# A change to a kernel

A Trainium2 kernel in raw Bass. Each change is traced through the code before it is run; then its result is given, and at the end why.

## The inputs

From the reference program:

~~~python
kernel_name = 'mk_xattn_ffn_d1_seqx_r2_f4ff48'
~~~

The reference program's inputs, by name, type and shape:

~~~text
x: float32 [2, 1024, 512]
ctx_768: float32 [2, 2048, 384]
L0_xattn_ln1_g: float32 [512]
L0_xattn_ln1_b: float32 [512]
L0_xattn_ln2_g: float32 [384]
L0_xattn_ln2_b: float32 [384]
L0_xattn_Wq: float32 [512, 512]
L0_xattn_bq: float32 [512]
L0_xattn_Wk: float32 [384, 512]
L0_xattn_bk: float32 [512]
L0_xattn_Wv: float32 [384, 512]
L0_xattn_bv: float32 [512]
L0_xattn_Wo: float32 [512, 512]
L0_xattn_bo: float32 [512]
L0_ffn_q_node_w: float32 [15, 512]
L0_ffn_q_node_b: float32 [15]
L0_ffn_q_w1: float32 [16, 512, 64]
L0_ffn_q_b1: float32 [16, 64]
L0_ffn_q_w2: float32 [16, 64, 512]
L0_ffn_q_b2: float32 [16, 512]
L0_ffn_k_node_w: float32 [15, 512]
L0_ffn_k_node_b: float32 [15]
L0_ffn_k_w1: float32 [16, 512, 64]
L0_ffn_k_b1: float32 [16, 64]
L0_ffn_k_w2: float32 [16, 64, 512]
L0_ffn_k_b2: float32 [16, 512]
L0_ffn_v_node_w: float32 [15, 512]
L0_ffn_v_node_b: float32 [15]
L0_ffn_v_w1: float32 [16, 512, 64]
L0_ffn_v_b1: float32 [16, 64]
L0_ffn_v_w2: float32 [16, 64, 512]
L0_ffn_v_b2: float32 [16, 512]
~~~

## The kernel

This version passes the check below. Parts that the changes do not touch are left out, as marked.

~~~python
from contextlib import ExitStack
import numpy as np
import concourse.bass as bass
from concourse import mybir
F32 = mybir.dt.float32
F32R = mybir.dt.float32r
F16 = mybir.dt.float16
I32 = mybir.dt.int32
ALU = mybir.AluOpType
ACT = mybir.ActivationFunctionType
AX = mybir.AxisListType
ds = bass.ds
P = 128
BANK = 512
EPS = 1e-5
def build(nc, x, ctx, ln1_g, ln1_b, ln2_g, ln2_b, Wq, bq, Wk, bk, Wv, bv, Wo, bo, trees, out):
    B, SQ, D = x.shape
    SC, DC = ctx.shape[1:]
    E = Wq.shape[1]
    KD, KC, KE = D // P, DC // P, E // P
    TQ, TC = SQ // P, SC // P
    NT = B * TQ
    NODES, _ = trees[0]["node_w"].shape
    LEAVES, _, HID = trees[0]["w1"].shape
    F = len(trees)
    SLOT_TILES = NT + LEAVES - 1
# ... lines 27 to 40 left out
    scope = top
    def sb(name, shape, dt=F32):
        return scope.enter_context(nc.sbuf_tensor(name, shape, dt))
    def sem(name):
        return top.enter_context(nc.semaphore(name))
    with top:
        pS = top.enter_context(nc.psum_tensor("pS", [P, 4 * BANK], F32))
        pT = [top.enter_context(nc.psum_tensor(f"pT{i}", [P, BANK], F32)) for i in range(2)]
        pZ = top.enter_context(nc.psum_tensor("pZ", [P, BANK], F32))
        pE = top.enter_context(nc.psum_tensor("pE", [P, BANK], F32))
        def bank(i):
            return pS[:, i * BANK:(i + 1) * BANK]
        ident = sb("ident", [P, P])
        node_scores = sb("node_scores", [P, NT, F * NODES])
        scope = cross_scope = ExitStack()
# ... lines 56 to 82 left out
        scope = fold_scope = ExitStack()
# ... lines 84 to 96 left out
        scope = cross_scope
# ... lines 98 to 111 left out
        x_res = sb("x_res", [P, D])
        x_resb = sb("x_resb", [P, D])
        x_mid = sb("x_mid", [P, D])
        x_norm = sb("x_norm", [P, D])
        x_normT = sb("x_normT", [P, D])
        cross_scope.close()
        scope = top
        slot_index = sb("slot_index", [P, F * HI_PAD], I32)
# ... lines 120 to 140 stand in the diff
        hT = [sb(f"hT{i}", [P, P], F32R) for i in range(2)]
        hT_one = [sb(f"hT_one{i}", [P, P], F32R) for i in range(2)]
        y_slot = [sb(f"y_slot{i}", [P, D]) for i in range(2)]
        leaf_scope.close()
        scope = route_scope = ExitStack()
        below_route = sb("below_route", [P, set0_words])
# ... lines 147 to 151 left out
        before = sb("before", [P, P], F16)
        ones_h = sb("ones_h", [P, P], F16)
        n_leaf = sb("n_leaf", [P, F * LEAVES], I32)
        n_tiles_i = sb("n_tiles_i", [P, F * LEAVES], I32)
# ... lines 156 to 160 left out
        part_i = sb("part_i", [P, 2 * FT], I32)
# ... lines 162 to 173 left out
        scope = self_scope = ExitStack()
# ... lines 175 to 178 left out
        kv_index = [sb(f"kv_index{i}", [P, 1], I32) for i in range(3)]
        k_rows = sb("k_rows", [P, D])
        v_rows = sb("v_rows", [P, D])
        q_rows = sb("q_rows", [P, D])
# ... lines 183 to 273 left out
        onehots_ready = sem("onehots_ready")
        ranks_filled = sem("ranks_filled")
        split_ready = sem("split_ready")
        slots_filled = sem("slots_filled")
        tables_ready = sem("tables_ready")
# ... lines 279 to 296 stand in the diff
        hid_step = sem("hid_step")
        hid_ready = sem("hid_ready")
        h_turned = sem("h_turned")
        hT_ready = sem("hT_ready")
        hT_one_ready = sem("hT_one_ready")
        y_filled = sem("y_filled")
# ... lines 303 to 305 left out
        kv_index_ready = sem("kv_index_ready")
        k_in = sem("k_in")
        v_in = sem("v_in")
# ... lines 309 to 313 left out
        q_index_ready = sem("q_index_ready")
        sq_in = sem("sq_in")
# ... lines 316 to 330 left out
        passed = {nc.vector.engine: sem("vector_passed"), nc.gpsimd.engine: sem("gpsimd_passed")}
        def split_product(pe, dst, left, right, first=True, last=True):
            pe.matmul(dst, left[0], right[0], start=first, stop=False)
            pe.matmul(dst, left[0], right[1], start=False, stop=False)
            return pe.matmul(dst, left[1], right[0], start=False, stop=last)
        def at_least(engine, semaphore, value):
            if not (isinstance(value, int) and value <= 0):
                engine.wait_ge(semaphore, value)
        def wait_apart(engine, semaphore, value):
            engine.wait_ge(semaphore, value)
            if not isinstance(value, int):
                engine.sem_inc(passed[engine.engine], 1)
        def layer_norm(dve, dst, src, step, at, rooted, done):
            nc.vector.bn_stats(ln_stats[:, :], src).then_inc(step, 1)
            wait_apart(dve, step, at + 1)
            nc.vector.bn_aggr(ln_mv[:, :], ln_stats[:, :]).then_inc(step, 1)
            dve.wait_ge(step, at + 2)
            nc.vector.tensor_scalar(ln_var[:, :], ln_mv[:, 1:2], EPS, None, ALU.add).then_inc(step, 1)
            dve.wait_ge(rooted, done)
            return nc.vector.tensor_scalar(dst, src, ln_mv[:, 0:1], ln_rstd[:, 0:1], ALU.subtract, ALU.mult)
# ... lines 351 to 372 stand in the diff
        def _(sp):
            blocks = "(k p) n -> p k n"
            sp.dma_start(wq_raw[:, :, :], Wq.rearrange(blocks, p=P)).then_inc(wq_in, 16)
            sp.dma_start(wk_raw[:, :, :], Wk.rearrange(blocks, p=P)).then_inc(wk_in, 16)
            row = 0
            for src, k in vectors:
                sp.dma_start(vector_rows[row:row + k, :], src.rearrange("(k p) -> k p", p=P)).then_inc(cols_in, 16)
                row += k
            sp.dma_start(out_bias[:, :], bo.rearrange("(a n) -> a n", a=1).broadcast_to([P, D])).then_inc(cols_in, 16)
            for f, tree in enumerate(trees):
                own = slice(f * NODES, (f + 1) * NODES)
                sp.dma_start(node_raw[own, :], tree["node_w"]).then_inc(node_in, 16)
                sp.dma_start(node_bias[:, own], tree["node_b"].rearrange("(a n) -> a n", a=1).broadcast_to([P, NODES])
# ... lines 386 to 388 left out
            def context_in(b):
                c_in = [c_in0, c_in1]
                def load(t, slot):
                    at_least(sp, c_normed, t + (b * TC - 1))
                    sp.dma_start(c_raw[slot][:, :], ctx_rows[ds((t + b * TC) * P, P), :]).then_inc(c_in[slot], 16)
# ... lines 394 to 398 left out
            def query_in(b):
                x_in = [x_in0, x_in1]
                def load(t, slot):
                    at_least(sp, x_normed, t + (b * TQ - 1))
                    sp.dma_start(x_raw[slot][:, :], x_rows[ds((t + b * TQ) * P, P), :]).then_inc(x_in[slot], 16)
                load(0, 0)
                load(1, 1)
                with sp.Fori(1, TQ // 2) as i:
                    load(i * 2, 0)
                    load(i * 2 + 1, 1)
            def cross_tail(b):
# ... lines 410 to 412 left out
                with sp.Fori(b * TQ, (b + 1) * TQ) as n:
                    sp.dma_start(x_res[:, :], x_rows[ds(n * P, P), :]).then_inc(res_in, 16)
                    sp.wait_ge(mid_ready, n + 1)
                    sp.dma_start(mid_rows[ds(n * P, P), :], x_mid[:, :]).then_inc(mid_stored, 16)
                    sp.wait_ge(mid_normed, n + 1)
                    sp.dma_start(norm_rows[ds(n * P, P), :], x_norm[:, :]).then_inc(norm_stored, 16)
            for b in range(B):
# ... lines 420 to 426 stand in the diff
                    sp.wait_ge(nodes_ready, NT)
                    sp.wait_ge(norm_stored, 16 * NT)
                    sp.wait_ge(mid_stored, 16 * NT)
# ... lines 430 to 459 stand in the diff
                def store(j, slot):
                    sp.wait_ge(y_ready, j + (SLOT_TILES * f + 1))
                    sp.dma_start(slot_rows[f][ds(j * P, P), :], y_slot[slot][:, :]).then_inc(y_stored[slot], 16)
                if f + 1 < F:
# ... lines 464 to 480 stand in the diff
                sp.dma_start(mid_tile[:, :], mid_rows[ds(n * P, P), :]).then_inc(mid_in, 16)
                sp.wait_ge(out_ready, n + 1)
                sp.dma_start(out_rows[ds(n * P, P), :], out_tile[:, :]).then_inc(out_stored, 16)
            sp.wait_ge(out_stored, 16 * NT)
# ... lines 485 to 487 left out
        def _(pe):
            pe.wait_ge(ident_ready, 1)
            def turn_weights(raw, kin, dst_bank):
                for e in range(KE):
                    for k in range(kin):
                        last = pe.transpose(dst_bank(e)[:, k * P:(k + 1) * P], raw[:, k, e * P:(e + 1) * P], ident[:, :])
                    last.then_inc(wT_filled, 1)
            pe.wait_ge(wq_in, 16)
            turn_weights(wq_raw, KD, bank)
            pe.wait_ge(cols_in, 16 * (len(vectors) + 1))
            pe.transpose(pE[:, 0:NV], vector_rows[:, :], ident[0:NV, 0:NV]).then_inc(cols_filled, 1)
# ... lines 499 to 627 left out
                def step(n, front, back, tail):
                    for j in range(SBANKS):
                        if back:
                            turn_probs(n - 1, j)
                        if tail and j == 3:
                            project_out(n - 2)
                        if front:
                            score(n, j)
                        if tail and j == 0:
                            turn_z(n - 2)
                    for part in range(4):
                        if back:
                            weigh(n - 1, part)
                        if tail and part == 1:
                            turn_norm(n - 2)
                        if tail and part == 2:
                            score_nodes(n - 2)
# ... lines 645 to 656 left out
            for f in range(F):
                pe.wait_ge(onehots_ready, 1)
                oh = onehot_h[:, f * W:(f + 1) * W]
                for back in range(1, NT):
                    pe.matmul(bank(f)[:, back * LEAVES:W], ones_h[:, :], oh[:, 0:W - back * LEAVES],
                              start=back == 1, stop=False, skip_group_check=True)
                pe.matmul(bank(f)[:, 0:W], before[:, :], oh, start=False, stop=True, skip_group_check=True)
                for t in range(NT):
                    last = pe.matmul(pT[0][:, f * LEAVES:(f + 1) * LEAVES], ones_h[:, :],
                                     oh[:, t * LEAVES:(t + 1) * LEAVES], start=t == 0, stop=t == NT - 1)
            last.then_inc(ranks_filled, 1)
            for f in range(F):
                pe.wait_ge(split_ready, 1)
                for t in range(NT):
                    last = pe.matmul(pT[1][:, f * HI_PAD:(f + 1) * HI_PAD], lo_hot[:, f * NT + t, :],
                                     hi_tok[:, f * NT + t, :], start=t == 0, stop=t == NT - 1)
            last.then_inc(slots_filled, 1)
# ... lines 674 to 722 stand in the diff
                    pe.wait_ge(k_in, (t + (n0 + 1)) * 16)
                    at_least(pe, kT_ready, t + n0)
                    for k in range(KD):
                        last = pe.transpose(pE[:, k * P:(k + 1) * P], k_rows[:, k * P:(k + 1) * P], ident[:, :])
# ... lines 727 to 730 left out
                with pe.Fori(1, TQ) as t:
# ... lines 732 to 734 left out
                def turn_query(n):
                    pe.wait_ge(sq_in, (n + 1) * 16)
                    at_least(pe, sq_ready, n)
                    for k in range(KD):
                        last = pe.transpose(pE[:, k * P:(k + 1) * P], q_rows[:, k * P:(k + 1) * P], ident[:, :])
# ... lines 740 to 764 left out
                def step(n, front, back, more=True):
                    for j in range(KBANKS):
                        if back:
                            sturn(n - 1, j)
                        if front:
                            sscore(n, j)
                    if front and more:
                        turn_query(n + 1)
                    if back:
                        sweigh(n - 1)
# ... lines 775 to 782 left out
        def _(act):
            for e in range(KE):
                act.wait_ge(wT_filled, e + 1)
                nc.scalar.copy(wqT[:, e, :], bank(e)).then_inc(wqT_ready, 1)
            for e in range(KE):
                act.wait_ge(wT_filled, 2 * KE + e + 1)
                nc.scalar.copy(wvT[:, e, :], bank(e)[:, 0:DC]).then_inc(wvT_ready, 1)
            m_bank = (pT[0], pT[1], pZ, pT[0])
            for k in range(KD):
                act.wait_ge(M_filled, k + 1)
                nc.scalar.copy(M_full[:, k, :], m_bank[k][:, 0:DC]).then_inc(M_full_ready, 1)
            for c in range(KC):
                act.wait_ge(N_filled, c + 1)
                nc.scalar.copy(N_hi[:, c, :], bank(c)).then_inc(N_hi_ready, 1)
            act.wait_ge(M_gained, KD)
            nc.scalar.copy(M_hi[:, :, :], M_gain[:, :, :]).then_inc(M_hi_ready, 1)
            def context(b):
                if b:
                    act.wait_ge(z_filled, TQ * b)
                def split(t, slot):
                    act.wait_ge(c_normed, t + (TC * b + 1))
                    nc.scalar.copy(ctx_hi[:, ds(t, 1), :], c_norm[slot][:, :]).then_inc(c_hi_ready, 1)
# ... lines 805 to 824 left out
            def cross(b):
                n0 = b * TQ
                def probs_hi(n, j, first=False):
# ... lines 828 to 833 left out
                    nc.scalar.copy(PT_hi[:, j * BANK:(j + 1) * BANK], pT[j % 2][:, :]).then_inc(PT_hi_ready, 1)
                def exp(n):
                    act.wait_ge(max_ready, n + 1)
                    at_least(act, probs_turned, n * SBANKS)
                    nc.scalar.activation(probs[:, :], pS[:, 0:SC], ACT.Exp, bias=neg_max[:, 0:1], scale=CROSS_SCALE,
                                         accum_out=row_sum[:, ds(n, 1)]).then_inc(exp_ready, 1)
                def z_hi(e):
                    act.wait_ge(zT_ready, (e + 1) * KC)
                    nc.scalar.copy(zT_hi[:, :], zT[:, :]).then_inc(zT_hi_ready, 1)
                def norm_T(e):
                    act.wait_ge(n_turned, e + 1)
                    nc.scalar.copy(x_normT[:, :], pE[:, :]).then_inc(nT_ready, 1)
                def step(n, front, back, tail, first=False):
                    for j in range(SBANKS):
                        if back:
                            probs_hi(n - 1, j, first)
                        if tail and j == 1:
                            z_hi(n - 2)
                    if front:
                        exp(n)
                    if tail:
                        norm_T(n - 2)
                step(n0, True, False, False)
                step(n0 + 1, True, True, False, first=True)
                with act.Fori(n0 + 2, n0 + TQ) as n:
                    step(n, True, True, True)
                step(n0 + TQ, False, True, True)
                step(n0 + TQ + 1, False, False, True)
            for b in range(B):
# ... lines 863 to 899 stand in the diff
                    act.wait_ge(sk_turned, t + (n0 + 1))
                    nc.scalar.copy(kT_hi[b][:, :, ds(t * P, P)], pE[:, :].rearrange("p (k n) -> p k n", k=KD)
                                   ).then_inc(kT_hi_ready, 1)
                    act.wait_ge(v_in, (t + (n0 + 1)) * 16)
                    nc.scalar.copy(v_hi[b][:, ds(t, 1), :], v_rows[:, :]).then_inc(v_hi_ready, 1)
                with act.Fori(0, TQ) as t:
                    keys(t)
                def query(n):
                    act.wait_ge(sq_turned, n + 1)
                    at_least(act, s_scored, n)
                    nc.scalar.copy(sq_hi[:, :], pE[:, :]).then_inc(sq_hi_ready, 1)
                def sprobs_hi(n, j):
                    act.wait_ge(s_turned, n * KBANKS + (j + 1))
                    if j == 0 and not (isinstance(n, int) and n == 0):
                        act.wait_ge(sz_filled, n)
                    nc.scalar.copy(sPT_hi[:, j * BANK:(j + 1) * BANK], pT[j % 2][:, :]).then_inc(sPT_hi_ready, 1)
                def sexp(n):
                    act.wait_ge(s_max_ready, n + 1)
                    at_least(act, s_turned, n * KBANKS)
                    nc.scalar.activation(sprobs[:, :], pS[:, 0:SQ], ACT.Exp, bias=sneg_max[:, 0:1], scale=SELF_SCALE,
                                         accum_out=srow_sum[:, ds(n, 1)]).then_inc(s_exp_ready, 1)
                def step(n, front, back, more=True):
                    for j in range(KBANKS):
                        if back:
                            sprobs_hi(n - 1, j)
                    if front:
                        sexp(n)
                        if more:
                            query(n + 1)
# ... lines 929 to 936 left out
        def _(dve):
            dve.wait_ge(cols_filled, 1)
            nc.vector.tensor_copy(columns[:, :], pE[:, 0:NV]).then_inc(columns_ready, 1)
# ... lines 940 to 943 left out
            for e in range(KE):
                dve.wait_ge(wT_filled, KE + e + 1)
                nc.vector.tensor_copy(wkT[:, e, :], (pT[0], pT[1], pZ, pE)[e][:, 0:DC]).then_inc(wkT_ready, 1)
            dve.wait_ge(node_filled, 1)
            nc.vector.tensor_copy(nodeT[:, :, :].rearrange("p k n -> p (k n)"), pE[:, 0:KD * F * NODES]).then_inc(nodeT_ready, 1)
# ... lines 949 to 952 left out
            nc.vector.tensor_tensor(M_lo[:, :, :], M_gain[:, :, :], M_hi[:, :, :].bitcast(F32), ALU.subtract).then_inc(M_ready, 1)
# ... lines 954 to 959 left out
            nc.vector.tensor_tensor(out_bias[:, :], bank(3), out_bias[:, :], ALU.add).then_inc(bias_ready, 1)
            def context(b):
                c_in = [c_in0, c_in1]
                n0 = TC * b
                def norm(t, slot):
                    dve.wait_ge(c_in[slot], (t + (n0 + 2 - slot)) * 8)
# ... lines 966 to 969 left out
                def low(t, slot):
                    dve.wait_ge(cT_hi_ready, t + (n0 + 1))
                    nc.vector.tensor_tensor(ctxT_lo[:, :, ds(t * P, P)], pT[slot][:, 0:DC].rearrange("p (k n) -> p k n", k=KC),
                                            ctxT_hi[:, :, ds(t * P, P)].bitcast(F32), ALU.subtract).then_inc(cT_lo_ready, 1)
# ... lines 974 to 982 left out
            def queries(b):
# ... lines 984 to 986 left out
                def low(n):
                    q, cols = n % 2, slice(n % XQ_TILES * P, (n % XQ_TILES + 1) * P)
                    dve.wait_ge(xT_hi_ready, n + 1)
                    nc.vector.tensor_tensor(xT_lo[:, :, cols], pT[q][:, :].rearrange("p (k n) -> p k n", k=KD),
                                            xT_hi[:, :, cols].bitcast(F32), ALU.subtract).then_inc(xT_lo_ready, 1)
                for h in range(HALVES):
# ... lines 993 to 1005 left out
                    for c in range(KC):
# ... lines 1007 to 1009 left out
                        nc.vector.tensor_scalar(q_full[:, c, h * BANK:(h + 1) * BANK], bank(c), u_col[:, c:c + 1],
                                                g2c[:, c:c + 1], ALU.add, ALU.mult).then_inc(q_full_ready, 1)
            def cross(b):
# ... lines 1013 to 1023 left out
                def normalise(n):
                    dve.wait_ge(exp_ready, n + 1)
                    nc.vector.reciprocal(inv_sum[:, :], row_sum[:, ds(n, 1)]).then_inc(inv_ready, 1)
# ... lines 1027 to 1029 left out
                    nc.vector.tensor_scalar(z_tile[:, :], pZ[:, 0:DC], inv_sum[:, 0:1], None, ALU.mult).then_inc(z_ready, 1)
                def affine(e):
                    dve.wait_ge(z_turned, e + 1)
                    at_least(dve, zT_lo_ready, e)
                    for c in range(KC):
                        cols = slice(c * P, (c + 1) * P)
                        nc.vector.tensor_scalar(zT[:, cols], pE[:, cols], g2c[:, c:c + 1], b2c[:, c:c + 1],
                                                ALU.mult, ALU.add).then_inc(zT_ready, 1)
                def residual(e):
# ... lines 1039 to 1041 left out
                    nc.vector.tensor_tensor(x_mid[:, :], pE[:, :], x_resb[:, :], ALU.add).then_inc(mid_ready, 1)
# ... lines 1043 to 1052 left out
                def step(n, front, back, tail):
                    for j in range(SBANKS):
                        if back:
                            probs_lo(n - 1, j)
                        if tail and j == 1:
                            affine(n - 2)
                    if tail:
                        residual(n - 2)
                    if front:
                        row_max(n)
                    if tail:
                        norm_mid(n - 2)
                        nodes(n - 2)
                    if back:
                        normalise(n - 1)
# ... lines 1068 to 1088 left out
            for k in range(len(reach)):
                wide = reach[k][:, :, :].rearrange("p t (n side) -> p t n side", side=2)
                own = right[:, :, 2 ** k - 1:2 ** (k + 1) - 1]
# ... lines 1092 to 1105 left out
            src = n_tiles
            for k in range(4):
# ... lines 1108 to 1110 left out
                src = scan[k]
# ... lines 1112 to 1114 left out
            for f in range(F):
                own = place[:, f * NT:(f + 1) * NT, :]
# ... lines 1117 to 1141 left out
            then(v.tensor_reduce(leaf_f[:, :], leaf_cmp[:, :, :], AX.X, ALU.add))
# ... lines 1143 to 1145 left out
            v.tensor_copy(slot_index[:, :], pT[1][:, 0:F * HI_PAD]).then_inc(tables_ready, 1)
            dve.wait_ge(tables_ready, 1)
            y_stored = [y_stored0, y_stored1]
            for f in range(F):
                n0 = SLOT_TILES * f
                dve.wait_ge(b1_in, 16 * (f + 1))
# ... lines 1152 to 1158 stand in the diff
                    v.tensor_scalar(hid_parts[q][:, 0:HID], hid[q][:, :], 0.0, None, ALU.max).then_inc(hid_step, 1)
                    dve.wait_ge(hid_step, (j + n0) * 2 + 2)
                    v.scalar_tensor_tensor(hid_parts[q][:, HID:2 * HID], hid[q][:, :], 0.0,
                                           hid_parts[q][:, 0:HID].bitcast(F32), ALU.max, ALU.subtract).then_inc(hid_ready, 1)
                def hidden_one(j, q):
                    dve.wait_ge(hT_ready, j + (n0 + 1))
                    at_least(dve, y_filled, j + (n0 - 1))
                    if isinstance(j, int) and j + n0 == 0:
                        dve.wait_ge(hT_ones, 2)
                    v.tensor_copy(hT_one[q][0:HID, :], hT[q][0:HID, :].bitcast(F32)).then_inc(hT_one_ready, 1)
                def result(j, q):
                    dve.wait_ge(y_filled, j + (n0 + 1))
                    at_least(dve, y_stored[q], (j + (n0 - q)) * 8)
                    v.tensor_copy(y_slot[q][:, :], bank(2 + q)).then_inc(y_ready, 1)
# ... lines 1173 to 1184 stand in the diff
                    for q in range(2):
                        dve.wait_ge(y_stored[q], 16 * ((F * SLOT_TILES + 1 - q) // 2))
                with dve.Fori(0, TQ) as t:
                    dve.wait_ge(kT_hi_ready, t + (n0 + 1))
                    v.tensor_tensor(kT_lo[b][:, :, ds(t * P, P)], pE[:, :].rearrange("p (k n) -> p k n", k=KD),
                                    kT_hi[b][:, :, ds(t * P, P)].bitcast(F32), ALU.subtract).then_inc(kT_ready, 1)
                def query(n):
                    dve.wait_ge(sq_hi_ready, n + 1)
                    v.tensor_tensor(sq_lo[:, :], pE[:, :], sq_hi[:, :].bitcast(F32), ALU.subtract).then_inc(sq_ready, 1)
                def sprobs_lo(n, j):
                    dve.wait_ge(sPT_hi_ready, n * KBANKS + (j + 1))
                    cols = slice(j * BANK, (j + 1) * BANK)
                    v.tensor_tensor(sPT_lo[:, cols], pT[j % 2][:, :], sPT_hi[:, cols].bitcast(F32), ALU.subtract
# ... lines 1198 to 1203 left out
                def result(n):
                    dve.wait_ge(s_exp_ready, n + 1)
                    at_least(dve, out_ready, n)
                    v.reciprocal(sinv_sum[:, :], srow_sum[:, ds(n, 1)]).then_inc(s_inv_ready, 1)
                    dve.wait_ge(s_inv_ready, n + 1)
                    dve.wait_ge(sz_filled, n + 1)
                    dve.wait_ge(mid_in, (n + 1) * 16)
                    at_least(dve, out_stored, n * 16)
                    v.scalar_tensor_tensor(out_tile[:, :], pZ[:, :], sinv_sum[:, 0:1], mid_tile[:, :], ALU.mult, ALU.add
                                           ).then_inc(out_ready, 1)
                def step(n, front, back, more=True):
                    for j in range(KBANKS):
                        if back:
                            sprobs_lo(n - 1, j)
                    if front:
                        srow_max(n)
                        if more:
                            query(n + 1)
                    if back:
                        result(n - 1)
# ... lines 1224 to 1231 left out
        def _(pool):
            g = nc.gpsimd
            g.memset(ident[:, :], 0.0).then_inc(ident_zero, 1)
# ... lines 1235 to 1239 left out
            for b in range(B):
                def context_root(t):
                    root(pool, c_norm_step, (t + TC * b) * 3, c_rooted)
                def low(t, slot):
                    wait_apart(pool, c_hi_ready, t + (TC * b + 1))
                    g.tensor_tensor(ctx_lo[:, ds(t, 1), :], c_norm[slot][:, :], ctx_hi[:, ds(t, 1), :].bitcast(F32),
                                    ALU.subtract).then_inc(c_lo_ready, 1)
# ... lines 1247 to 1258 left out
                def take_query(n, t):
                    at_least(pool, scored, n)
                    g.tensor_copy(q_hi[:, :, :], q_full[:, :, ds(t * P, P)]).then_inc(q_hi_ready, 1)
# ... lines 1262 to 1264 left out
                def tail(e):
                    pool.wait_ge(res_in, (e + 1) * 16)
                    at_least(pool, mid_ready, e)
                    g.tensor_tensor(x_resb[:, :], x_res[:, :], out_bias[:, :], ALU.add).then_inc(res_ready, 1)
                    pool.wait_ge(zT_hi_ready, e + 1)
                    g.tensor_tensor(zT_lo[:, :], zT[:, :], zT_hi[:, :].bitcast(F32), ALU.subtract).then_inc(zT_lo_ready, 1)
# ... lines 1271 to 1277 left out
                with pool.Fori(0, TQ - 3) as t:
# ... lines 1279 to 1286 left out
            pool.wait_ge(mid_stored, 16 * NT)
            g.memset(ones_h[:, :], 1.0).then_inc(route_consts, 1)
            g.memset(before[:, :], 1.0).then_inc(route_consts, 1)
            pool.wait_ge(route_consts, 2)
            g.affine_select(out=before[:, :], in_=before[:, :], compare_op=ALU.is_gt, fill=0.0, base=0,
# ... lines 1292 to 1325 stand in the diff
                                         in_offset=bass.IndirectOffsetOnAxis(ap=row_index[q][:, 0:1], axis=0)
                                         ).then_inc(slot_in[q], 16)
# ... lines 1328 to 1336 stand in the diff
                g.tensor_copy(index[:, :], token_slot[:, ds(n + f * NT, 1)]).then_inc(index_ready, 1)
                wait_apart(pool, index_ready, n_index)
                g.indirect_dma_start(out=rows[:, :], out_offset=None, in_=slot_rows[f],
                                     in_offset=bass.IndirectOffsetOnAxis(ap=index[:, 0:1], axis=0)).then_inc(landed, 16)
            for b in range(B):
                n0 = b * TQ
# ... lines 1343 to 1364 stand in the diff
_OUT = ((2, 1024, 512), "float32")
def kernel(**inputs):
    import concourse.bacc as _bacc
    from concourse.bass_utils import run_bass_kernel_spmd as _run
    nc = _bacc.Bacc("TRN2", target_bir_lowering=False, num_devices=1)
    arrays, aps = {}, {}
    for name in _INS:
        a = np.ascontiguousarray(inputs[name])
        arrays[f"in_{name}_dram"] = a
        aps[name] = nc.dram_tensor(f"in_{name}_dram", a.shape, mybir.dt.from_np(a.dtype), kind="ExternalInput").ap()
    out = nc.dram_tensor("out_0_dram", _OUT[0], mybir.dt.from_np(np.dtype(_OUT[1])), kind="ExternalOutput").ap()
    trees = [{n: aps[f"L0_ffn_{t}_{n}"] for n in _LEAF} for t in _TREES]
    build(nc, aps["x"], aps["ctx_768"], *[aps["L0_xattn_" + n] for n in _XATTN], trees, out)
    r = _run(nc, [arrays], core_ids=[0])
    return r.results[0]["out_0_dram"]
~~~

## The check

Each version is built for the chip and then run in the instruction-level simulator with its race detector on. The run must end, and the outputs must be finite and agree with the reference within bounds. A version can fail by a data race, a semaphore race, a deadlock, NaN or inf, wrong values, a read of memory that it has not written, or a refusal by the build. The simulator fills memory that was never written with NaN and refuses most reads of bytes that still belong to an earlier tile.

## Change 1, to the kernel above

~~~diff
--- before.py
+++ after.py
@@ -120,21 +120,26 @@
         token_slot = sb("token_slot", [P, F * NT], I32)
         tile_leaf = sb("tile_leaf", [P, F * HI_PAD], I32)
         scope = leaf_scope = ExitStack()
-        w1, b1B, w2_hi, w2_lo = [], [], [], []
+        w1, b1B, w2_hi, w2_lo, w2_wide, w2_once = [], [], [], [], [], []
         def leaf_set(i):
+            nonlocal scope
             w1.append(sb(f"w1_{i}", [P, KD, LEAVES * HID]))
             b1B.append(sb(f"b1B{i}", [P, LEAVES * HID]))
+            scope = incoming_scope = ExitStack()
+            w2_wide.append(sb(f"w2_wide{i}", [P, LEAVES, D]))
+            w2_once.append(sb(f"w2_once{i}", [P, LEAVES, D]))
+            incoming_scope.close()
+            scope = leaf_scope
             w2_hi.append(sb(f"w2_hi{i}", [P, LEAVES, D], F32R))
             w2_lo.append(sb(f"w2_lo{i}", [P, LEAVES, D], F32R))
         leaf_set(0)
-        w2_raw = [sb(f"w2_raw{i}", [P, D]) for i in range(2)]
         b2_raw = sb("b2_raw", [LEAVES, D])
         b2_hi = sb("b2_hi", [LEAVES, D], F32R)
         b2_lo = sb("b2_lo", [LEAVES, D], F32R)
-        set0_words = KD * LEAVES * HID + LEAVES * HID + 2 * LEAVES * D + 2 * D + 3 * D
+        set0_words = KD * LEAVES * HID + LEAVES * HID + 2 * LEAVES * D + 3 * D
         leaf_set(1)
-        row_index = [sb(f"row_index{i}", [P, 1], I32) for i in range(2)]
-        x_slot = [sb(f"x_slot{i}", [P, D]) for i in range(2)]
+        row_index = [sb(f"row_index{i}", [P, 1], I32) for i in range(4)]
+        x_slot = [sb(f"x_slot{i}", [P, D]) for i in range(4)]
         x_slotT = [sb(f"x_slotT{i}", [P, D]) for i in range(2)]
         hid = [sb(f"hid{i}", [P, HID]) for i in range(2)]
         hid_parts = [sb(f"hid_parts{i}", [P, 2 * HID], F32R) for i in range(2)]
@@ -279,18 +284,18 @@
         w1_in = sem("w1_in")
         b1_in = sem("b1_in")
         b2_in = sem("b2_in")
-        w2_in0 = sem("w2_in0")
-        w2_in1 = sem("w2_in1")
+        w2_in = sem("w2_in")
         w2_hi_ready = sem("w2_hi_ready")
         w2_lo_ready = sem("w2_lo_ready")
         b2_hi_ready = sem("b2_hi_ready")
         b2_ready = sem("b2_ready")
         b2_placed = sem("b2_placed")
-        w2_zeroed = sem("w2_zeroed")
         hT_ones = sem("hT_ones")
         index_ready = sem("index_ready")
         slot_in0 = sem("slot_in0")
         slot_in1 = sem("slot_in1")
+        slot_in2 = sem("slot_in2")
+        slot_in3 = sem("slot_in3")
         slot_turned = sem("slot_turned")
         slotT_ready = sem("slotT_ready")
         h_filled = sem("h_filled")
@@ -351,22 +356,25 @@
         def root(pool, step, at, rooted):
             pool.wait_ge(step, at + 3)
             nc.gpsimd.tensor_tensor(ln_rstd[:, :], ln_var[:, :], minus_half[:, :], ALU.pow).then_inc(rooted, 1)
-        def walk(engine, step, odd, split_leaf=None):
+        def walk(engine, step, n0, split_leaf=None):
             def turn(i):
                 for k in range(4):
-                    step(i * 4 + (k + 3), (k + 3 + odd) % 2)
+                    step(i * 4 + (k + 3), (k + 3 + n0) % 4)
                     if split_leaf and k % 2:
-                        split_leaf(i * 2 + k // 2, k // 2)
+                        split_leaf(i * 2 + k // 2, i)
             for m in range(3):
-                step(m, (m + odd) % 2)
+                step(m, (m + n0) % 4)
             turn(0)
             with engine.Fori(1, (SLOT_TILES - 3) // 4) as i:
                 turn(i)
             for m in range(SLOT_TILES, SLOT_TILES + 3):
-                step(m, (m + odd) % 2)
+                step(m, (m + n0) % 4)
                 if split_leaf and m < SLOT_TILES + 2:
-                    l = LEAVES - 2 + m - SLOT_TILES
-                    split_leaf(l, l % 2)
+                    split_leaf(LEAVES - 2 + m - SLOT_TILES, LEAVES // 2 - 1)
+        W2_IN = 3 * 16
+        W2_QUADS = LEAVES // 4
+        def w2_in_before(f):
+            return W2_IN * (W2_QUADS + (f - 1) * (LEAVES // 2 - 1))
         assert (SLOT_TILES - 3) % 4 == 0 and (SLOT_TILES - 3) // 2 == LEAVES - 2
         block = top.enter_context(nc.Block())
         @block.sync
@@ -420,7 +428,10 @@
                 context_in(b)
                 query_in(b)
                 cross_tail(b)
-            w2_in = [w2_in0, w2_in1]
+            def leaf_w2(f, l, n):
+                src = trees[f]["w2"][ds(l, n), :, :].rearrange("l h n -> h l n")
+                for dst in (w2_wide[f % 2][0:HID], w2_wide[f % 2][HID:P], w2_once[f % 2][0:HID]):
+                    sp.dma_start(dst[:, ds(l, n), :], src).then_inc(w2_in, 16)
             def leaf_weights(f):
                 tree = trees[f]
                 if f == 0:
@@ -430,30 +441,26 @@
                 else:
                     sp.wait_ge(tables_ready, 1)
                     sp.wait_ge(b2_placed, 32 * f)
+                    sp.wait_ge(w2_lo_ready, LEAVES * f)
                 if f >= 2:
                     sp.wait_ge(y_filled, SLOT_TILES * (f - 1))
                     sp.wait_ge(hid_ready, SLOT_TILES * (f - 1))
+                sp.dma_start(b2_raw[:, :], tree["b2"]).then_inc(b2_in, 16)
+                leaf_w2(f, 0, 4)
                 for k in range(KD):
                     sp.dma_start(w1[f % 2][:, k, :].rearrange("p (l h) -> p l h", l=LEAVES),
                                  tree["w1"][:, k * P:(k + 1) * P, :].rearrange("l p h -> p l h")).then_inc(w1_in, 16)
                 sp.dma_start(b1B[f % 2][:, :], tree["b1"].rearrange("(a l) h -> a (l h)", a=1)
                              .broadcast_to([P, LEAVES * HID])).then_inc(b1_in, 16)
-                sp.dma_start(b2_raw[:, :], tree["b2"]).then_inc(b2_in, 16)
-                leaf_w2(f, 0, 0)
-                leaf_w2(f, 1, 1)
+                if f == 0:
+                    for quad in range(1, W2_QUADS):
+                        sp.wait_ge(w2_in, W2_IN * quad)
+                        leaf_w2(0, quad * 4, 4)
                 sp.wait_ge(b2_ready, f + 1)
-                sp.wait_ge(w2_zeroed, min(f + 1, 2))
-                for row, src in ((HID, b2_hi), (HID + 32, b2_lo)):
+                for row, src in ((HID, b2_hi), (HID + 1, b2_lo)):
                     sp.dma_start(w2_lo[f % 2][row:row + 1, :, :].rearrange("a l n -> a (l n)").bitcast(F32),
                                  src[:, :].bitcast(F32)).then_inc(b2_placed, 16)
-            def leaf_w2(f, l, slot):
-                at_least(sp, w2_lo_ready, l + (f * LEAVES - 1))
-                for half in range(2):
-                    sp.dma_start(w2_raw[slot][half * HID:(half + 1) * HID, :],
-                                 trees[f]["w2"][ds(l, 1), :, :].rearrange("a h n -> (a h) n")).then_inc(w2_in[slot], 16)
             leaf_weights(0)
-            for l in range(2, LEAVES):
-                leaf_w2(0, l, l % 2)
             y_stored = [y_stored0, y_stored1]
             for f in range(F):
                 odd = SLOT_TILES * f % 2
@@ -464,17 +471,15 @@
                     leaf_weights(f + 1)
                 store(0, odd)
                 store(1, 1 - odd)
-                with sp.Fori(0, (SLOT_TILES - 7) // 4) as i:
+                with sp.Fori(0, LEAVES // 2 - 2) as i:
                     for k in range(2):
                         store(i * 4 + (2 * k + 2), odd)
                         store(i * 4 + (2 * k + 3), 1 - odd)
-                        if f + 1 < F:
-                            leaf_w2(f + 1, i * 2 + (2 + k), k)
-                for j in range(SLOT_TILES - 5, SLOT_TILES):
+                    if f + 1 < F:
+                        sp.wait_ge(w2_in, i * W2_IN + (w2_in_before(f + 1) + W2_IN))
+                        leaf_w2(f + 1, i * 2 + 4, 2)
+                for j in range((LEAVES // 2 - 2) * 4 + 2, SLOT_TILES):
                     store(j, (j + odd) % 2)
-                    l = LEAVES - 2 + (j - (SLOT_TILES - 5)) // 2
-                    if f + 1 < F and (j - (SLOT_TILES - 5)) % 2 and l < LEAVES:
-                        leaf_w2(f + 1, l, l % 2)
             for q in range(2):
                 sp.wait_ge(y_stored[q], 16 * ((F * SLOT_TILES + 1 - q) // 2))
             with sp.Fori(0, NT) as n:
@@ -674,49 +679,49 @@
             pe.wait_ge(tables_ready, 1)
             for f in range(F):
                 n0 = SLOT_TILES * f
-                slot_in = [slot_in0, slot_in1]
+                slot_in = [slot_in0, slot_in1, slot_in2, slot_in3]
                 pe.wait_ge(w1_in, 16 * KD * (f + 1))
                 def turn_rows(j, q):
-                    pe.wait_ge(slot_in[q], (j + (n0 + 2 - q)) * 8)
+                    pe.wait_ge(slot_in[q], (j + (n0 + 4 - q)) * 4)
                     at_least(pe, slotT_ready, j + (n0 - 1))
                     for k in range(KD):
-                        last = pe.transpose(bank(q)[:, k * P:(k + 1) * P], x_slot[q][:, k * P:(k + 1) * P], ident[:, :])
+                        last = pe.transpose(bank(q % 2)[:, k * P:(k + 1) * P], x_slot[q][:, k * P:(k + 1) * P], ident[:, :])
                     last.then_inc(slot_turned, 1)
                 def first_layer(j, q):
                     leaf = pe.value_load(tile_leaf[0:1, ds(j + f * HI_PAD, 1)], min_val=0, max_val=LEAVES - 1)
                     pe.wait_ge(slotT_ready, j + (n0 + 1))
                     at_least(pe, hid_ready, j + (n0 - 1))
                     for k in range(KD):
-                        last = pe.matmul(pT[q][:, 0:HID], x_slotT[q][:, k * P:(k + 1) * P],
+                        last = pe.matmul(pT[0][:, q * HID:(q + 1) * HID], x_slotT[q][:, k * P:(k + 1) * P],
                                          w1[f % 2][:, k, ds(leaf * HID, HID)], start=k == 0, stop=k == KD - 1)
                     last.then_inc(h_filled, 1)
                 def turn_hidden(j, q):
                     pe.wait_ge(hid_ready, j + (n0 + 1))
                     at_least(pe, hT_ready, j + (n0 - 1))
-                    pe.transpose((pZ, pE)[q][:, 0:P], hid_parts[q][:, :].bitcast(F32), ident[:, :]).then_inc(h_turned, 1)
+                    pe.transpose(pZ[:, q * P:(q + 1) * P], hid_parts[q][:, :].bitcast(F32), ident[:, :]).then_inc(h_turned, 1)
                 def second_layer(j, q):
                     leaf = pe.value_load(tile_leaf[0:1, ds(j + f * HI_PAD, 1)], min_val=0, max_val=LEAVES - 1)
                     pe.wait_ge(hT_ready, j + (n0 + 1))
                     pe.wait_ge(hT_one_ready, j + (n0 + 1))
                     at_least(pe, y_ready, j + (n0 - 1))
                     pe.matmul(bank(2 + q), hT[q][:, :], w2_hi[f % 2][:, ds(leaf, 1), :], start=True, stop=False)
-                    pe.matmul(bank(2 + q), hT_one[q][:, :], w2_lo[f % 2][:, ds(leaf, 1), :], start=False, stop=True
-                              ).then_inc(y_filled, 1)
+                    pe.matmul(bank(2 + q), hT_one[q][0:HID + 2, :], w2_lo[f % 2][0:HID + 2, ds(leaf, 1), :],
+                              start=False, stop=True).then_inc(y_filled, 1)
                 def step(m, q):
                     edge = isinstance(m, int)
                     if not edge or m < SLOT_TILES:
                         turn_rows(m, q)
                     if not edge or 1 <= m <= SLOT_TILES:
-                        first_layer(m - 1, 1 - q)
+                        first_layer(m - 1, (q + 1) % 2)
                     if not edge or 2 <= m <= SLOT_TILES + 1:
-                        turn_hidden(m - 2, q)
+                        turn_hidden(m - 2, q % 2)
                     if edge and m == 2:
                         pe.wait_ge(w2_lo_ready, LEAVES * (f + 1))
                         pe.wait_ge(b2_placed, 32 * (f + 1))
                         pe.wait_ge(hT_ones, 2)
                     if not edge or 3 <= m:
-                        second_layer(m - 3, 1 - q)
-                walk(pe, step, n0 % 2)
+                        second_layer(m - 3, (q + 1) % 2)
+                walk(pe, step, n0)
             for b in range(B):
                 n0 = b * TQ
                 def turn_keys(t):
@@ -863,37 +868,37 @@
                 context(b)
                 queries(b)
                 cross(b)
-            w2_in = [w2_in0, w2_in1]
             def b2_high(f):
                 act.wait_ge(b2_in, 16 * (f + 1))
                 nc.scalar.copy(b2_hi[:, :], b2_raw[:, :]).then_inc(b2_hi_ready, 1)
-            def w2_high(f, l, slot):
-                act.wait_ge(w2_in[slot], (l + (f * LEAVES + 2 - slot)) * 16)
-                nc.scalar.copy(w2_hi[f % 2][:, ds(l, 1), :], w2_raw[slot][:, :]).then_inc(w2_hi_ready, 1)
+            def w2_high(f, l, i):
+                landed = W2_IN if isinstance(i, int) and i == 0 else i * W2_IN
+                act.wait_ge(w2_in, landed + w2_in_before(f))
+                nc.scalar.copy(w2_hi[f % 2][:, ds(l, 1), :], w2_wide[f % 2][:, ds(l, 1), :]).then_inc(w2_hi_ready, 1)
             b2_high(0)
-            with act.Fori(0, LEAVES // 2) as i:
-                w2_high(0, i * 2, 0)
-                w2_high(0, i * 2 + 1, 1)
+            for quad in range(W2_QUADS):
+                own = slice(quad * 4, quad * 4 + 4)
+                act.wait_ge(w2_in, W2_IN * (quad + 1))
+                nc.scalar.copy(w2_hi[0][:, own, :], w2_wide[0][:, own, :]).then_inc(w2_hi_ready, 4)
             for f in range(F):
                 n0 = SLOT_TILES * f
                 def rows_T(j, q):
                     act.wait_ge(slot_turned, j + (n0 + 1))
                     at_least(act, h_filled, j + (n0 - 1))
-                    nc.scalar.copy(x_slotT[q][:, :], bank(q)).then_inc(slotT_ready, 1)
+                    nc.scalar.copy(x_slotT[q % 2][:, :], bank(q % 2)).then_inc(slotT_ready, 1)
                 def hidden_T(j, q):
                     act.wait_ge(h_turned, j + (n0 + 1))
                     at_least(act, y_filled, j + (n0 - 1))
-                    nc.scalar.copy(hT[q][:, :], (pZ, pE)[q][:, 0:P]).then_inc(hT_ready, 1)
+                    nc.scalar.copy(hT[q][:, :], pZ[:, q * P:(q + 1) * P]).then_inc(hT_ready, 1)
                 def step(m, q):
                     edge = isinstance(m, int)
                     if not edge or m < SLOT_TILES:
                         rows_T(m, q)
                     if not edge or 2 <= m <= SLOT_TILES + 1:
-                        hidden_T(m - 2, q)
-                odd = n0 % 2
+                        hidden_T(m - 2, q % 2)
                 if f + 1 < F:
                     b2_high(f + 1)
-                walk(act, step, odd, (lambda l, slot: w2_high(f + 1, l, slot)) if f + 1 < F else None)
+                walk(act, step, n0, (lambda l, i: w2_high(f + 1, l, i)) if f + 1 < F else None)
             for b in range(B):
                 n0 = b * TQ
                 def keys(t):
@@ -1152,7 +1157,7 @@
                 def hidden(j, q):
                     leaf = dve.value_load(tile_leaf[0:1, ds(j + f * HI_PAD, 1)], min_val=0, max_val=LEAVES - 1)
                     dve.wait_ge(h_filled, j + (n0 + 1))
-                    v.tensor_tensor(hid[q][:, :], pT[q][:, 0:HID], b1B[f % 2][:, ds(leaf * HID, HID)], ALU.add
+                    v.tensor_tensor(hid[q][:, :], pT[0][:, q * HID:(q + 1) * HID], b1B[f % 2][:, ds(leaf * HID, HID)], ALU.add
                                     ).then_inc(hid_step, 1)
                     dve.wait_ge(hid_step, (j + n0) * 2 + 1)
                     at_least(dve, h_turned, j + (n0 - 1))
@@ -1173,12 +1178,20 @@
                 def step(m, q):
                     edge = isinstance(m, int)
                     if not edge or 1 <= m <= SLOT_TILES:
-                        hidden(m - 1, 1 - q)
+                        hidden(m - 1, (q + 1) % 2)
                     if not edge or 2 <= m <= SLOT_TILES + 1:
-                        hidden_one(m - 2, q)
+                        hidden_one(m - 2, q % 2)
                     if not edge or 3 <= m:
-                        result(m - 3, 1 - q)
-                walk(dve, step, n0 % 2)
+                        result(m - 3, (q + 1) % 2)
+                def w2_low(l, i):
+                    dve.wait_ge(w2_hi_ready, l + ((f + 1) * LEAVES + 1))
+                    v.tensor_tensor(w2_lo[(f + 1) % 2][0:HID, ds(l, 1), :], w2_once[(f + 1) % 2][0:HID, ds(l, 1), :],
+                                    w2_hi[(f + 1) % 2][0:HID, ds(l, 1), :].bitcast(F32),
+                                    ALU.subtract).then_inc(w2_lo_ready, 1)
+                if f + 1 < F:
+                    dve.wait_ge(b2_hi_ready, f + 2)
+                    v.tensor_tensor(b2_lo[:, :], b2_raw[:, :], b2_hi[:, :].bitcast(F32), ALU.subtract).then_inc(b2_ready, 1)
+                walk(dve, step, n0, w2_low if f + 1 < F else None)
             for b in range(B):
                 n0 = b * TQ
                 if b == 0:
@@ -1292,34 +1305,25 @@
                             pattern=[[1, P]], channel_multiplier=-1).then_inc(route_consts, 1)
             g.iota(iota_i[:, :], pattern=[[1, P]], base=0, channel_multiplier=0).then_inc(route_consts, 1)
             g.iota(token_i[:, :], pattern=[[P, NT]], base=0, channel_multiplier=1).then_inc(route_consts, 1)
-            w2_in = [w2_in0, w2_in1]
-            def b2_low(f):
-                pool.wait_ge(b2_hi_ready, f + 1)
-                g.tensor_tensor(b2_lo[:, :], b2_raw[:, :], b2_hi[:, :].bitcast(F32), ALU.subtract).then_inc(b2_ready, 1)
-            def w2_low(f, l, slot):
-                wait_apart(pool, w2_hi_ready, l + (f * LEAVES + 1))
-                g.tensor_tensor(w2_lo[f % 2][0:HID, ds(l, 1), :], w2_raw[slot][0:HID, :],
-                                w2_hi[f % 2][0:HID, ds(l, 1), :].bitcast(F32), ALU.subtract).then_inc(w2_lo_ready, 1)
             pool.wait_ge(route_consts, 5)
-            g.memset(w2_lo[0][HID:P, :, :].bitcast(F32), 0.0).then_inc(w2_zeroed, 1)
-            pool.wait_ge(w2_zeroed, 1)
-            b2_low(0)
-            with pool.Fori(0, LEAVES // 2) as i:
-                w2_low(0, i * 2, 0)
-                w2_low(0, i * 2 + 1, 1)
+            pool.wait_ge(b2_hi_ready, 1)
+            g.tensor_tensor(b2_lo[:, :], b2_raw[:, :], b2_hi[:, :].bitcast(F32), ALU.subtract).then_inc(b2_ready, 1)
+            for quad in range(W2_QUADS):
+                own = slice(quad * 4, quad * 4 + 4)
+                pool.wait_ge(w2_hi_ready, 4 * (quad + 1))
+                g.tensor_tensor(w2_lo[0][0:HID, own, :], w2_once[0][0:HID, own, :], w2_hi[0][0:HID, own, :].bitcast(F32), ALU.subtract
+                                ).then_inc(w2_lo_ready, 4)
             pool.wait_ge(tables_ready, 1)
             pool.wait_ge(w2_lo_ready, LEAVES)
             for q in range(2):
-                g.memset(hT_one[q][HID:P, :].bitcast(F32), 1.0).then_inc(hT_ones, 1)
+                g.memset(hT_one[q][HID:HID + 2, :].bitcast(F32), 1.0).then_inc(hT_ones, 1)
                 pool.wait_ge(hT_ones, q + 1)
-            g.memset(w2_lo[1][HID:P, :, :].bitcast(F32), 0.0).then_inc(w2_zeroed, 1)
-            pool.wait_ge(w2_zeroed, 2)
-            slot_in = [slot_in0, slot_in1]
+            slot_in = [slot_in0, slot_in1, slot_in2, slot_in3]
             for f in range(F):
                 n0 = SLOT_TILES * f
                 def gather(j, q):
-                    at_least(pool, slot_turned, j + (n0 - 1))
-                    at_least(pool, slot_in[q], (j + (n0 - q)) * 8)
+                    at_least(pool, slot_turned, j + (n0 - 3))
+                    at_least(pool, slot_in[q], (j + (n0 - q)) * 4)
                     g.tensor_copy(row_index[q][:, :], slot_index[:, ds(j + f * HI_PAD, 1)]).then_inc(index_ready, 1)
                     wait_apart(pool, index_ready, j + (n0 + 1))
                     g.indirect_dma_start(out=x_slot[q][:, :], out_offset=None, in_=norm_rows,
@@ -1328,9 +1332,7 @@
                 def step(m, q):
                     if not isinstance(m, int) or m < SLOT_TILES:
                         gather(m, q)
-                if f + 1 < F:
-                    b2_low(f + 1)
-                walk(pool, step, n0 % 2, (lambda l, slot: w2_low(f + 1, l, slot)) if f + 1 < F else None)
+                walk(pool, step, n0)
             for q, stored in enumerate((y_stored0, y_stored1)):
                 pool.wait_ge(stored, 16 * ((F * SLOT_TILES + 1 - q) // 2))
             def rows_of(f, index, rows, index_ready, n, n_index, landed):
@@ -1343,22 +1345,22 @@
                 def keys(t):
                     n = t + n0
                     at_least(pool, sk_turned, n)
-                    rows_of(1, kv_index[0], k_rows, kv_index_ready, n, n * 2 + 1, k_in)
-                    rows_of(2, kv_index[1], v_rows, kv_index_ready, n, n * 2 + 2, v_in)
+                    rows_of(0, kv_index[0], k_rows, kv_index_ready, n, n * 2 + 1, k_in)
+                    rows_of(1, kv_index[1], v_rows, kv_index_ready, n, n * 2 + 2, v_in)
                     wait_apart(pool, v_hi_ready, n + 1)
                     g.tensor_tensor(v_lo[b][:, ds(t, 1), :], v_rows[:, :], v_hi[b][:, ds(t, 1), :].bitcast(F32),
                                     ALU.subtract).then_inc(v_ready, 1)
                     pool.wait_ge(v_ready, n + 1)
                 def query(n):
                     at_least(pool, sq_turned, n)
-                    rows_of(0, kv_index[2], q_rows, q_index_ready, n, n + 1, sq_in)
+                    rows_of(2, kv_index[2], q_rows, q_index_ready, n, n + 1, sq_in)
                 keys(0)
                 with pool.Fori(1, TQ) as t:
                     keys(t)
                 query(n0)
                 with pool.Fori(n0 + 1, n0 + TQ) as n:
                     query(n)
-_TREES = ["q", "k", "v"]
+_TREES = ["k", "v", "q"]
 _LEAF = ["node_w", "node_b", "w1", "b1", "w2", "b2"]
 _XATTN = ["ln1_g", "ln1_b", "ln2_g", "ln2_b", "Wq", "bq", "Wk", "bk", "Wv", "bv", "Wo", "bo"]
 _INS = ["x", "ctx_768"] + ["L0_xattn_" + n for n in _XATTN] + [f"L0_ffn_{t}_{n}" for t in _TREES for n in _LEAF]
~~~

### Trace

1. The diff, hunk by hunk.
- Allocation: `w2_raw` goes. `w2_wide[i]` and `w2_once[i]` are allocated in `incoming_scope`, which closes before `w2_hi[i]` and `w2_lo[i]` are allocated. `set0_words` drops `2 * D`. `row_index` and `x_slot` go from 2 to 4.
- Semaphores: `w2_in0/1` become one `w2_in`, `w2_zeroed` goes, `slot_in2/3` are added.
- `walk`: the slot is now `(m + n0) % 4`, and `split_leaf` receives the trip `i`. `W2_IN = 48`, `W2_QUADS` and `w2_in_before` are new.
- Sync queue: `leaf_w2` issues three DMAs per group of leaves. There is a new wait on `w2_lo_ready`, and the bias rows move to `HID` and `HID + 1`.
- PE: `first_layer` now writes `pT[0][:, q * HID:(q + 1) * HID]` instead of `pT[q]`. `turn_hidden` writes `pZ[:, q * P:(q + 1) * P]` instead of `(pZ, pE)[q]`. The second matmul of `second_layer` contracts over `0:HID + 2`.
- ACT: `w2_high` reads `w2_wide`, and `hidden_T` reads `pZ[:, q * P:(q + 1) * P]`.
- DVE: `hidden` reads `pT[0][:, q * HID:(q + 1) * HID]`, and `w2_low` and the `b2_lo` subtraction for `f + 1` move here from GpSimd.
- GpSimd: the `w2_lo` memsets go, the `hT_one` memset shrinks to two rows, and the gathers use four slots.
- Tree order becomes k, v, q, with the `rows_of` indices changed.

2. Numbers. B = 2, SQ = 1024 and D = 512 give TQ = 8, NT = 16 and SLOT_TILES = 15 + LEAVES. The assert gives (12 + LEAVES) // 2 = LEAVES − 2, so LEAVES = 16 and SLOT_TILES = 31. `hid_parts` is `[P, 2 * HID]` and is transposed onto P partitions, so HID = 64. W2_QUADS = 4 and F = 3.

3. Aliasing. If freed space is reused in order, `w2_hi[i]` lies on `w2_wide[i]` and `w2_lo[i]` on `w2_once[i]`, 16 × 512 × 4 = 32 KiB per partition each. Is every leaf written under its own name before it is read? ACT writes `w2_hi` rows 0:128 per leaf after `w2_in`. `w2_lo` rows 0:64 come from the subtraction and rows 64 and 65 from the bias DMAs. PE reads `w2_lo[...][0:HID + 2]`, exactly those 66 rows, so the removed memsets leave no unwritten row in reach. `hT_one` rows 0:64 come from `hidden_one` and rows 64:66 from the memset, which starts at partition 64. The reload for f = 2 follows `sp.wait_ge(y_filled, SLOT_TILES * (f - 1))`, so PE has finished with tree 0's weights.

4. `w2_in` counts. Tree 0 issues four groups of 48, each behind `sp.wait_ge(w2_in, W2_IN * quad)`, ending at 192 = `w2_in_before(1)`. Tree 1 first waits `w2_lo_ready >= 16`, which implies 192 has landed, and loads leaves 0 to 3, reaching 240. The loop runs i = 0..5, waits 240 + 48i and loads leaves 2i + 4 and 2i + 5, ending at 528 = 48 × (4 + 7) = `w2_in_before(2)`. ACT at trip i = 0 (leaves 0, 1) and i = 1 (leaves 2, 3) waits 240. At i = 2 (leaves 4, 5) it waits 288, which the sync trip 0 supplies. The tail passes 7 and waits 192 + 336 = 528 for leaves 14 and 15. Only one group is in flight at a time, so each threshold means that the whole group has landed. The stores cover j = 0, 1, then 2..25, then 26..30.

5. Gather slots. For slot q and global index J = j + n0, PE waits `(J + 4 - q) * 4`: J = 0 gives 16, J = 4 gives 32, and J = 31 with q = 3 gives 128, the eighth use of slot 3. GpSimd refills `x_slot[q]` after `slot_turned >= J - 3`, the count reached when tile J − 4 has been turned. The ring of four closes on that line.

6. `pT[0]`. `pT` is declared `[P, BANK]`, so columns 0:64 and 64:128 lie in one bank, and both outputs span all 128 partitions. PE `first_layer(j)` waits `slotT_ready >= j + n0 + 1` and `at_least(pe, hid_ready, j + (n0 - 1))`. For f = 0: j = 0 writes columns 0:64 and raises `h_filled` to 1. DVE `hidden(0)` waits `h_filled >= 1` and reads columns 0:64. PE `first_layer(1)` has q = 1 and waits `hid_ready >= 0`, which `at_least` skips. It writes columns 64:128 of the same bank as soon as `slotT_ready >= 2`.

Does anything else put the DVE read before that write? PE order is step 1: `turn_rows(1)`, `first_layer(0)`; step 2: `turn_rows(2)`, `first_layer(1)`, `turn_hidden(0)`. The wait `hid_ready >= 1` sits in `turn_hidden(0)`, after `first_layer(1)`. `turn_rows(2)` waits only on `slot_in[2]` and `slotT_ready >= 1`, and ACT's `rows_T(1)` waits on `slot_turned` alone at that point. No chain runs through DVE. The Trainium skill, "PSUM — Partial Sum Buffer", states that two engines on one bank and quadrant at once collide even at disjoint columns, and that semaphores must guard by bank and quadrant rather than by address. The old code kept the two tiles apart in `pT[0]` and `pT[1]`. The PE write of tile 1 and the DVE read of tile 0 are an unordered pair on one bank. A middle trip has the same gap: `first_layer(10)` waits `hid_ready >= 9`, which covers tile 8 but not tile 9.

7. `pZ` repeats the pattern. `turn_hidden(1)` writes columns 128:256 after `hid_ready >= 2` and `hT_ready >= 0`, while ACT `hidden_T(0)` reads columns 0:128 after `h_turned >= 1`. Between the two PE transposes stand `turn_rows(3)`, waiting `slotT_ready >= 2`, and `first_layer(2)`, waiting `slotT_ready >= 3`. ACT raises that to 3 in `rows_T(2)`, which precedes `hidden_T(0)` in its step 2. The read therefore remains unordered against the write, a second bank conflict.

8. Values in the shared banks. `start=k == 0` clears the bank's written-bits but not its data, and each four-matmul group finishes before the next begins. The sums stay right apart from the collision.

9. Remaining places. DVE's `b2_lo` write for tree f + 1 waits `b2_hi_ready >= f + 2`, which follows the `b2_raw` load, issued after `b2_placed >= 32 * (f + 1)`, so the earlier bias DMAs have read `b2_lo`. A cycle is not found: `leaf_weights(1)` waits `b2_ready >= 2`, which DVE raises before its walk, though after `b1_in >= 16`, already issued in `leaf_weights(0)`. With trees k, v, q, `rows_of(0)` feeds keys, `rows_of(1)` values and `rows_of(2)` queries. Whether `below_route` still covers set 0 is not worked out here; `set0_words` drops exactly the two removed `w2_raw` tiles.

10. Weighing. The shortened contraction reads exactly the rows that are written, and the weight pipeline and the four-slot ring each close on a quoted wait. The two shared banks do not. The missing order is a property of the semaphore graph and holds on every schedule. The first pair met is PE `first_layer(1)` against DVE `hidden(0)` on `pT[0]` in tree 0, followed by the `pZ` pair. The forecast is a failure by a data race, as a PSUM bank conflict.

Verdict before the run: it fails with a data race (chance of passing: 12 in 100).

### Result

The version failed with a data race.

~~~text
PsumBankConflict: PSUM bank conflict (core 0): PE WRITE(pT0) and the earlier DVE READ(pT0) both use PSUM bank 4, partitions 0-31, and nothing orders them: the earlier instruction is DVE instruction #656 and engine PE is only synchronized with DVE instructions through #654.
Prior Instruction I-6971 : DVE TensorTensor out=[dt.float32@hid0_set:[[64, 128], [1, 64]]] in=[dt.float32@pT0_set:[[512, 128], [1, 64]], dt.float32@b1B0_set:R[DVE_tmp_6976][[1024, 128], [1, 64]]] op=AluOpType.add  update:S[hid_step]++1
Current Instruction I-2117 :  PE Matmult out=[dt.float32@pT0_set+64:[[512, 128], [1, 64]]] in=[dt.float32@w1_0_set:R[PE_tmp_2115][[4096, 128], [1, 64]], dt.float32@x_slotT1_set:[[512, 128], [1, 128]]] start_tensor_calc=True stop_tensor_calc=False tile_size=(128, 128) tile_position=(0, 0) 
~~~

## Trying a fix

Steps 6 and 7 found it. In the message, PE WRITE(pT0) at `pT0_set+64` is `first_layer(1)`, and DVE #656 is `hidden(0)`. PE's knowledge of DVE ends at #654. The bank is 4. Alternating tiles need separate banks again, for `pT` and `pZ` alike.

~~~diff
--- before.py
+++ after.py
@@ -693,5 +693,5 @@
                     at_least(pe, hid_ready, j + (n0 - 1))
                     for k in range(KD):
-                        last = pe.matmul(pT[0][:, q * HID:(q + 1) * HID], x_slotT[q][:, k * P:(k + 1) * P],
+                        last = pe.matmul(pT[q][:, 0:HID], x_slotT[q][:, k * P:(k + 1) * P],
                                          w1[f % 2][:, k, ds(leaf * HID, HID)], start=k == 0, stop=k == KD - 1)
                     last.then_inc(h_filled, 1)
@@ -699,5 +699,5 @@
                     pe.wait_ge(hid_ready, j + (n0 + 1))
                     at_least(pe, hT_ready, j + (n0 - 1))
-                    pe.transpose(pZ[:, q * P:(q + 1) * P], hid_parts[q][:, :].bitcast(F32), ident[:, :]).then_inc(h_turned, 1)
+                    pe.transpose((pZ, pE)[q][:, 0:P], hid_parts[q][:, :].bitcast(F32), ident[:, :]).then_inc(h_turned, 1)
                 def second_layer(j, q):
                     leaf = pe.value_load(tile_leaf[0:1, ds(j + f * HI_PAD, 1)], min_val=0, max_val=LEAVES - 1)
@@ -890,5 +890,5 @@
                     act.wait_ge(h_turned, j + (n0 + 1))
                     at_least(act, y_filled, j + (n0 - 1))
-                    nc.scalar.copy(hT[q][:, :], pZ[:, q * P:(q + 1) * P]).then_inc(hT_ready, 1)
+                    nc.scalar.copy(hT[q][:, :], (pZ, pE)[q][:, 0:P]).then_inc(hT_ready, 1)
                 def step(m, q):
                     edge = isinstance(m, int)
@@ -1158,5 +1158,5 @@
                     leaf = dve.value_load(tile_leaf[0:1, ds(j + f * HI_PAD, 1)], min_val=0, max_val=LEAVES - 1)
                     dve.wait_ge(h_filled, j + (n0 + 1))
-                    v.tensor_tensor(hid[q][:, :], pT[0][:, q * HID:(q + 1) * HID], b1B[f % 2][:, ds(leaf * HID, HID)], ALU.add
+                    v.tensor_tensor(hid[q][:, :], pT[q][:, 0:HID], b1B[f % 2][:, ds(leaf * HID, HID)], ALU.add
                                     ).then_inc(hid_step, 1)
                     dve.wait_ge(hid_step, (j + n0) * 2 + 1)
~~~

Tiles of opposite parity now use different banks, and a bank's next write waits for `hid_ready` or `hT_ready` of the tile two earlier, which is its last reader. No semaphore count or SBUF size changes, and the weight pipeline and the four-slot ring stay. The remaining risk is a second fault that the early stop hid, in the overlaid `w2_wide` and `w2_hi` space or in the 66-row contraction. The counts recounted in the trace close, so a pass is likely. Chance of passing: 86 in 100.

The patched version passed the check.

The run confirms that the version with separate banks passes the simulator's check; it was not run on a chip. The patch cures the fault: PE may still write one tile while DVE or ACT reads the other parity's tile. It gives up the packing into one bank, so the leaf phase again uses `pT[1]` and `pE`. The `pT` and `pZ` hunks passed together, so neither is proven alone.

## Why change 1 failed

The rule that decides the case comes from the Trainium skill, "PSUM — Partial Sum Buffer": two engines on one bank and quadrant at once collide, even at disjoint columns. Before the change, the waits reaching tile j − 2 sufficed, because tile j − 1 sat in another bank. On a chip, harm comes when the accesses overlap: status 1004 and mostly wrong reads.

The trace in hindsight. Step 6 decided it, with the right bank, engines and columns. Step 4 is loose in one place: `for quad in range(1, W2_QUADS)` puts the `w2_in` wait before the last three groups of tree 0 only, and the first is issued without it; its counts stand. Step 7's `pZ` conflict was not run to a message; the patched version does not have it, since the transpose and `hidden_T` use `(pZ, pE)[q][:, 0:P]`. Step 3 rested on a guess about how freed SBUF space is reused, and step 9 left `below_route` unchecked. The patched version keeps the aliasing, the `w2_in` counts (192, 240, 288, 528) and the four-slot ring unchanged, so its pass settles those doubts for the simulator only.

To carry over. When two alternating PSUM buffers are folded into column ranges of one bank, check that each PE write is ordered, directly or through other waits, after the other engine's read of the immediately preceding tile. A wait that reaches two tiles back was sized for separate banks.
